# A change to a kernel

A Trainium2 kernel in Tile. Each change is traced through the code before it is run; then its result is given, and at the end why.

## The inputs

The reference program's inputs, by name, type and shape:

~~~text
L0_attn_x: float32 [4, 1024, 128]
L0_attn_W_in: float32 [128, 512]
L0_attn_conv_w: float32 [256, 4]
L0_attn_conv_b: float32 [256]
L0_attn_W_xproj: float32 [256, 40]
L0_attn_W_dt: float32 [8, 256]
L0_attn_b_dt: float32 [256]
L0_attn_A_log: float32 [256, 16]
L0_attn_D: float32 [256]
L0_attn_W_out: float32 [256, 128]
L0_ffn_wg: float32 [128, 8]
L0_ffn_w1: float32 [8, 128, 512]
L0_ffn_b1: float32 [8, 512]
L0_ffn_w2: float32 [8, 512, 128]
L0_ffn_b2: float32 [8, 128]
L1_attn_Wq: float32 [128, 128]
L1_attn_Wk: float32 [128, 128]
L1_attn_Wv: float32 [128, 128]
L1_attn_Wo: float32 [128, 128]
L1_attn_Wf1: float32 [128, 8]
L1_attn_Wf2: float32 [8, 128]
L1_attn_Wg1: float32 [128, 8]
L1_attn_Wg2: float32 [8, 128]
L1_attn_norm_weight: float32 [128]
L1_ffn_phi_w: float32 [2048, 128]
L1_ffn_phi_b: float32 [2048]
L1_ffn_expert_w: float32 [64, 128, 128]
L1_ffn_expert_b: float32 [64, 128]
~~~

## The kernel

This version passes the check below. Parts that the changes do not touch are left out, as marked.

~~~python
from contextlib import ExitStack
import concourse.bass as bass
import concourse.tile as tile
from concourse import mybir
from concourse._compat import with_exitstack
from concourse.masks import make_identity, make_upper_triangular
F32 = mybir.dt.float32
I32 = mybir.dt.int32
BF16 = mybir.dt.bfloat16
AF = mybir.ActivationFunctionType
ALU = mybir.AluOpType
AX = mybir.AxisListType
PSUM = bass.MemoryType.PSUM
DRAM = bass.MemoryType.DRAM
P = 128
B, S, D = 4, 1024, 128
T = B * S
NT = T // P
EPS = 1e-5
E, K, H, CAP = 8, 2, 512, 1024
NHC = H // P
NSLOT = E * CAP
NSB = NSLOT // P
DI, DS, DC, DR = 256, 16, 4, 8
NC = DI // P
XO = (0, 32, 64)
POOL_STATES = frozenset(n for n in range(DS) if n * 6 % DS >= 6)
NE, PS = 64, 32
NS = NE * PS
NSC = NS // P
NH, HD = 16, 8
GO = 32
ENGINES = {
# ... lines 34 to 36 left out
COLS = {}
# ... lines 38 to 48 left out
NCOLS = _n
@with_exitstack
def macaron_kernel(ctx: ExitStack, tc: tile.TileContext, a: dict, out: bass.AP):
    nc = tc.nc
    const = ctx.enter_context(tc.tile_pool(name="const", bufs=1))
    small = ctx.enter_context(tc.tile_pool(name="small", bufs=2))
    dram = ctx.enter_context(tc.tile_pool(name="dram", bufs=1, space=DRAM))
    x = const.tile([P, NT, D], F32, name="x")
# ... lines 57 to 59 left out
    def load(name, shape, pool=const, eng=nc.scalar):
        t = pool.tile(shape, F32, name=name, tag=name)
        eng.dma_start(out=t, in_=a[name])
        return t
    cols = load("cols", [P, NCOLS])
    wg = load("wg", [D, E])
    ident = const.tile([P, P], F32, name="ident")
    make_identity(nc, ident)
    eps_t = const.tile([P, 1], F32, name="eps_t")
    nc.gpsimd.memset(eps_t, EPS)
    half_t = const.tile([P, 1], F32, name="half_t")
    nc.gpsimd.memset(half_t, -0.5)
    y2_d = dram.tile([K * T + NSLOT, D], F32, name="y2_d")
    zero = const.tile([P, 512], F32, name="zero")
# ... lines 74 to 80 left out
    def ln_begin(tag):
        return (
            const.tile([P, NT, 2], F32, name=f"mv{tag}"),
            const.tile([P, NT], F32, name=f"rstd{tag}"),
            const.tile([P, NT], F32, name=f"nmr{tag}"),
        )
    def ln_stats(ln, j0, n=4):
        for j in range(j0, j0 + n):
            st = small.tile([P, 6], F32, name="st", bufs=4)
            nc.vector.bn_stats(st, x[:, j, :])
            nc.vector.bn_aggr(ln[0][:, j, :], st)
        nc.vector.tensor_scalar(
            ln[1][:, j0 : j0 + n], ln[0][:, j0 : j0 + n, 1], EPS, None, ALU.add
        )
    def ln_root(ln, j0, n=4):
        mv, rstd, nmr = ln
        js = slice(j0, j0 + n)
        nc.gpsimd.tensor_tensor(
            rstd[:, js], rstd[:, js], half_t.to_broadcast([P, n]), ALU.pow
        )
        nc.vector.scalar_tensor_tensor(
            nmr[:, js], mv[:, js, 0], -1.0, rstd[:, js], ALU.mult, ALU.mult
        )
    def ln_group(ln, j0):
        ln_stats(ln, j0)
        ln_root(ln, j0)
    def ln_apply(dst, j, ln):
        _, rstd, nmr = ln
        nc.scalar.activation(
            dst, x[:, j, :], AF.Identity, bias=nmr[:, j : j + 1], scale=rstd[:, j : j + 1]
        )
    def moe_layer(w1, w2, b2, tag, ln, after):
        xn_d = dram.tile([T, D], F32, name=f"xn_d{tag}")
        with ExitStack() as s:
            rp = s.enter_context(tc.tile_pool(name=f"route{tag}", bufs=1))
            src = rp.tile([P, NSB], I32, name="src")
            dest = rp.tile([P, NSB], I32, name="dest")
            gate = rp.tile([P, K, NT], F32, name="gate")
            with ExitStack() as s1:
                tp = s1.enter_context(tc.tile_pool(name=f"rtmp{tag}", bufs=1))
                wk = s1.enter_context(tc.tile_pool(name=f"rwork{tag}", bufs=4))
                ps = s1.enter_context(tc.tile_pool(name=f"rps{tag}", bufs=2, space=PSUM))
                ps1 = s1.enter_context(tc.tile_pool(name=f"rps1{tag}", bufs=1, space=PSUM))
                def iota(name, shape, pattern, base=0, mult=0, dtype=F32):
                    t = tp.tile(shape, dtype, name=name)
                    nc.gpsimd.iota(
                        t, pattern, base=base, channel_multiplier=mult,
                        allow_small_or_imprecise_dtypes=True,
                    )
                    return t
                tri_f = tp.tile([P, P], F32, name="tri_f")
                make_upper_triangular(nc, tri_f, val=1.0, diag=False)
                tri = tp.tile([P, P], BF16, name="tri")
                nc.gpsimd.tensor_copy(tri, tri_f)
                colp = ps1.tile([P, P], F32, name="colp")
                ones = tp.tile([P, P], BF16, name="ones")
# ... lines 137 to 142 left out
                keep = tp.tile([P, E, K * NT], F32, name="keep")
                nc.gpsimd.memset(keep, 1.0)
                nc.gpsimd.memset(keep[:, :, 0:1], 0.0)
                mask = tp.tile([P, E, 1 + K * NT], BF16, name="mask")
# ... lines 147 to 150 left out
                m = tp.tile([P, K, NT], F32, name="m")
                t1 = tp.tile([P, NT], F32, name="t1")
                end = tp.tile([P, K, NT], F32, name="end")
                sc = tp.tile([P, NT, E], F32, name="sc")
                eq = tp.tile([P, NT, E], F32, name="eq")
# ... lines 156 to 180 left out
                for j in range(0, NT, 4):
                    if j % 8 == 0:
                        lg = ps.tile([P, 8, E], F32, name="lg")
                    xn = wk.tile([P, 4, D], F32, name="xn")
                    pt = ps.tile([P, 4, P], F32, name="pt")
# ... lines 186 to 189 left out
                    xT = wk.tile([P, 4, P], F32, name="xT")
# ... lines 191 to 197 left out
                C = K * NT
                tot = ps1.tile([P, E * C], F32, name="tot")
                nc.tensor.matmul(tot, ones, mask[:, :, 0:C], start=True, stop=True)
                pre = ps1.tile([P, E * C], F32, name="pre")
                nc.tensor.matmul(pre, tri, mask[:, :, 1:], start=True, stop=True)
                pos = tp.tile([P, E * C], F32, name="pos")
# ... lines 204 to 209 left out
                slot = tp.tile([P, C], F32, name="slot")
# ... lines 211 to 214 left out
                full = tp.tile([P, C], F32, name="full")
                nc.vector.tensor_tensor(full, slot, end_f, ALU.is_ge)
                slot_i = tp.tile([P, C], I32, name="slot_i")
# ... lines 218 to 220 left out
                hl_i = tp.tile([P, 2, C], I32, name="hl_i")
                nc.vector.tensor_scalar(hl_i[:, 0, :], slot_i, P - 1, None, ALU.bitwise_and)
                nc.vector.tensor_scalar(hl_i[:, 1, :], slot_i, 7, None, ALU.logical_shift_right)
                hl = tp.tile([P, 2, C], BF16, name="hl")
                nc.vector.tensor_copy(hl, hl_i)
                inv = ps1.tile([P, 2, NSB], F32, name="inv")
                W = 8
                for c0 in range(0, C, W):
                    cs = slice(c0, c0 + W)
                    lo = wk.tile([P, W, P], BF16, name="lo")
# ... lines 231 to 235 left out
                    hi = wk.tile(hb, BF16, name="hi")
# ... lines 237 to 240 left out
                    hv = wk.tile([P, W, 2, NSB], BF16, name="hv")
# ... lines 242 to 250 left out
                none = tp.tile([P, NSB], F32, name="none")
                nc.vector.tensor_scalar(none, inv[:, 1, :], 0.0, None, ALU.is_equal)
                nc.vector.tensor_tensor(none, none, spare, ALU.mult)
                row = tp.tile([P, NSB], F32, name="row")
# ... lines 255 to 260 left out
                d = tp.tile([P, NT], F32, name="d")
                nc.gpsimd.tensor_tensor(d, m[:, 1, :], m[:, 0, :], ALU.subtract)
                nc.scalar.activation(d, d, AF.Exp)
                g1 = tp.tile([P, NT], F32, name="g1")
# ... lines 265 to 270 left out
            with ExitStack() as s1:
                gp = s1.enter_context(tc.tile_pool(name=f"gath{tag}", bufs=16))
                wk = s1.enter_context(tc.tile_pool(name=f"ework{tag}", bufs=2))
                yp = s1.enter_context(tc.tile_pool(name=f"ey{tag}", bufs=3))
                ps = s1.enter_context(tc.tile_pool(name=f"eps{tag}", bufs=2, space=PSUM))
                psh = s1.enter_context(tc.tile_pool(name=f"epsh{tag}", bufs=3, space=PSUM))
                NBLK = NSB // 4
                gs, dTs, hTs, eos = {}, {}, {}, {}
                spacer = wk.tile([P, 1], F32, name="spacer")
                def gather(c):
                    gs[c] = gp.tile([P, D], F32, name="g")
                    nc.gpsimd.indirect_dma_start(
                        out=gs[c], out_offset=None, in_=xn_d,
                        in_offset=bass.IndirectOffsetOnAxis(ap=src[:, c : c + 1], axis=0),
                    )
                def scatter(c):
                    d = nc.gpsimd.indirect_dma_start(
                        out=y2_d,
                        out_offset=bass.IndirectOffsetOnAxis(ap=dest[:, c : c + 1], axis=0),
                        in_=eos[c // 4][:, c % 4, :], in_offset=None,
                    )
                    tc.declare_no_dep(d.ins, group=f"rows{tag}", reason="rows of their own")
                    tc.add_to_no_dep_group(f"rows{tag}", d.ins)
                def turn(blk):
                    pt = ps.tile([P, 4, P], F32, name="pt")
                    for i in range(4):
                        nc.tensor.transpose(pt[:, i, :], gs.pop(blk * 4 + i), ident)
                    dTs[blk] = wk.tile([P, 4 * P], F32, name="dT")
                    nc.vector.tensor_copy(dTs[blk], pt.rearrange("p i q -> p (i q)"))
                def hidden(blk):
                    e = blk * 4 * P // CAP
                    dT = dTs.pop(blk)
                    hT = hTs[blk] = wk.tile([P, NHC, 4 * P], F32, name="hT")
                    for hc in range(NHC):
                        ph = psh.tile([P, 4 * P], F32, name="ph")
# ... lines 306 to 312 left out
                def output(blk):
                    e = blk * 4 * P // CAP
                    hT = hTs.pop(blk)
                    po = ps.tile([P, 4, D], F32, name="po")
# ... lines 317 to 322 left out
                    eos[blk] = wk.tile([P, 4, D], F32, name="eo", bufs=4)
# ... lines 324 to 326 left out
                AHEAD = 3
# ... lines 328 to 347 left out
                for j in range(0, NT, 4):
                    y = yp.tile([P, K, 4, D], F32, name="y")
# ... lines 350 to 364 left out
    def mamba_layer(ln, ln_next):
        HB = 512
        NJ = HB // P
        bc_d = dram.tile([B, 2, 2, DS, HB], F32, name="bc_d")
        with ExitStack() as s:
            wp = s.enter_context(tc.tile_pool(name="mw", bufs=1))
            xp = s.enter_context(tc.tile_pool(name="mx", bufs=2))
            bp = s.enter_context(tc.tile_pool(name="mb", bufs=2))
            tp = s.enter_context(tc.tile_pool(name="mtmp", bufs=2))
            wk = s.enter_context(tc.tile_pool(name="mwork", bufs=4))
            ps = s.enter_context(tc.tile_pool(name="mps", bufs=1, space=PSUM))
            psb = s.enter_context(tc.tile_pool(name="mpsb", bufs=1, space=PSUM))
            psa = s.enter_context(tc.tile_pool(name="mpsa", bufs=4, space=PSUM))
            psy = s.enter_context(tc.tile_pool(name="mpsy", bufs=1, space=PSUM))
            w_in = load("w_in", [D, 2 * DI], wp)
            w_x = load("w_x", [P, NC, XO[2] + DS], wp)
            w_dt = load("w_dt", [DR, DI], wp)
            w_out = load("w_out", [P, NC, D], wp)
            cw = wp.tile([P, DC, DI], F32, name="cw")
            nc.scalar.dma_start(
                out=cw.rearrange("p k c -> p (k c)"), in_=a["conv_wT"].partition_broadcast(P)
            )
            for k in range(DC):
                nc.vector.tensor_tensor(cw[:, k, :], cw[:, k, :], w_in[:, :DI], ALU.mult)
            def col(name, c):
                i = COLS[name].start + c
                return cols[:, i : i + 1]
            A = wp.tile([P, NC * DS], F32, name="A")
            nc.scalar.activation(A, cols[:, COLS["A_log"]], AF.Exp)
            nc.vector.tensor_scalar(A, A, -1.0, None, ALU.mult)
            dg = wp.tile([P, NC, P], F32, name="dg")
            for c in range(NC):
                nc.vector.tensor_scalar(dg[:, c, :], ident, col("D", c), None, ALU.mult)
            xTs = {}
            def prologue(b, h, r, ps=ps, tag="mm"):
                if h == 0:
                    xTs[b] = xp.tile([P, DC - 1 + S], F32, name="xT")
                    nc.gpsimd.memset(xTs[b][:, 0 : DC - 1], 0.0)
                r.update(b=b, h=h)
                xT = xTs[b]
                o = DC - 1 + h * HB
                xns = []
                for i in range(NJ):
                    g = b * (S // P) + h * NJ + i
                    xn = wk.tile([P, D], F32, name="xn")
                    ln_apply(xn, g, ln)
                    xns.append(xn)
                yield
                pt = ps.tile([P, NJ, P], F32, name="pt", tag=tag)
                for i in range(NJ):
                    nc.tensor.transpose(pt[:, i, :], xns[i], ident)
                yield
                nc.scalar.copy(xT[:, o : o + HB], pt.rearrange("p i q -> p (i q)"))
                yield
                zs = bp.tile([P, NC, HB], F32, name="zs")
                uc = bp.tile([P, NC, HB], F32, name="uc")
                pu = None
                for q in range(2 * NC + 1):
                    old, c = pu, q % NC
                    if q > 0:
                        if q <= NC:
                            nc.scalar.activation(
                                uc[:, q - 1, :], old, AF.Identity, bias=col("conv_b", q - 1)
                            )
                        else:
                            nc.scalar.copy(zs[:, q - 1 - NC, :], old)
                    if q < 2 * NC:
                        pu = ps.tile([P, HB], F32, name="pu", tag=tag)
                    if q < NC:
                        for k in range(DC):
                            nc.tensor.matmul(
                                pu, cw[:, k, c * P : (c + 1) * P],
# ... lines 437 to 445 left out
                nc.scalar.activation(uc, uc, AF.Silu)
                nc.scalar.activation(zs, zs, AF.Silu)
                yield
                dbc = r["dbc"] = bp.tile([XO[2] + DS, HB], F32, name="dbc")
                pp = ps.tile([P, HB], F32, name="pp", tag=tag)
                for c in range(NC):
# ... lines 452 to 454 left out
                    )
                yield
                nc.scalar.copy(dbc, pp[: XO[2] + DS, :])
                for i in range(2):
# ... lines 459 to 461 left out
                delta = bp.tile([P, HB, NC], F32, name="delta")
                du = bp.tile([P, HB, NC], F32, name="du")
                e = tp.tile([P, HB, NC], F32, name="e")
                pd = None
                for c in range(NC + 1):
                    if c > 0:
# ... lines 468 to 473 left out
                    if c < NC:
                        pd = ps.tile([P, HB], F32, name="pd", tag=tag)
# ... lines 476 to 478 left out
                        )
                    yield
                nc.scalar.activation(e, e, AF.Exp, scale=-1.0)
                w = tp.tile([P, HB, NC], F32, name="w")
                nc.scalar.activation(w, e, AF.Identity, bias=one_t)
                yield
                l = tp.tile([P, HB, NC], F32, name="l")
                nc.scalar.activation(l, w, AF.Ln)
                nc.vector.scalar_tensor_tensor(w, w, -1.0, e, ALU.add, ALU.subtract)
                yield
                nc.vector.tensor_tensor(l, l, w, ALU.subtract)
# ... lines 490 to 492 left out
                )
                r.update(zs=zs, uc=uc, delta=delta, du=du)
                yield
            one_t = wp.tile([P, 1], F32, name="one_t")
            nc.gpsimd.memset(one_t, 1.0)
            NG = 4
            carry = {}
            def fetch(r, n):
                b, h = r["b"], r["h"]
                if n % NG == 0:
                    r["C", n // NG] = wk.tile([P, NG, HB], F32, name="Cs", bufs=3)
# ... lines 504 to 507 left out
                if n in POOL_STATES:
                    r["B", n] = wk.tile([P, HB], F32, name="Bs")
# ... lines 510 to 512 left out
                else:
                    r["B", n] = psb.tile([P, HB], F32, name="pb")
# ... lines 515 to 520 left out
            def feed(r, n):
                eng = nc.gpsimd if n in POOL_STATES else nc.vector
                dBu = r["dBu", n] = wk.tile([P, HB, NC], F32, name="dBu")
                eng.tensor_tensor(
                    dBu, r["du"], r.pop(("B", n)).unsqueeze(2).to_broadcast([P, HB, NC]),
                    ALU.mult,
                )
            def decay(r, n):
                for c in range(NC):
                    dA = r["dA", n, c] = psa.tile([P, HB], F32, name="dA")
                    nc.scalar.activation(
                        dA, r["delta"][:, :, c], AF.Exp,
                        scale=A[:, c * DS + n : c * DS + n + 1],
                    )
            def scan(r, n):
                b, h = r["b"], r["h"]
                dBu = r.pop(("dBu", n))
                hst = r["h", n] = wk.tile([P, HB, NC], F32, name="hst")
                for c in range(NC):
                    nc.vector.tensor_tensor_scan(
                        hst[:, :, c], r.pop(("dA", n, c)), dBu[:, :, c],
                        0.0 if h == 0 else carry[b][:, c, n : n + 1],
                        ALU.mult, ALU.add,
                    )
            def keep(r, n):
                b = r["b"]
                if r["h"] == 0:
                    if n == 0:
                        carry[b] = xp.tile([P, NC, DS], F32, name="carry")
                    nc.scalar.copy(carry[b][:, :, n], r["h", n][:, HB - 1, :])
            def times_c(r, n):
                hc = r["hc", n] = wk.tile([P, HB, NC], F32, name="hc", bufs=3)
                Cs = r["C", n // NG][:, n % NG, :]
                nc.gpsimd.tensor_tensor(
                    hc, r.pop(("h", n)), Cs.unsqueeze(2).to_broadcast([P, HB, NC]), ALU.mult
                )
            def sums(r, n):
                if n == 0:
                    r["py"] = psy.tile([P, NC, HB], F32, name="py")
# ... lines 560 to 569 left out
            def epilogue(r):
                zs = r["zs"]
                nc.vector.tensor_tensor(zs, zs, r["py"], ALU.mult)
                yield
                po = ps.tile([P, NJ, D], F32, name="po", tag="mm")
                for i in range(NJ):
                    for c in range(NC):
                        nc.tensor.matmul(
                            po[:, i, :], zs[:, c, i * P : (i + 1) * P], w_out[:, c, :],
                            start=(c == 0), stop=(c == NC - 1),
                        )
                yield
                yield
                jj = r["b"] * (S // P) + r["h"] * NJ
                nc.vector.tensor_tensor(
                    x[:, jj : jj + NJ, :], x[:, jj : jj + NJ, :], po, ALU.add
                )
                yield
                ln_stats(ln_next, jj, NJ)
                yield
            halves = [(b, h) for b in range(B) for h in range(2)]
            rs = [{} for _ in halves]
            units = [(i, n) for i in range(len(halves)) for n in range(DS)]
            def at(f, k):
                if 0 <= k < len(units):
                    f(rs[units[k][0]], units[k][1])
            with tc.manual_schedule(engines=ENGINES):
                for _ in prologue(*halves[0], rs[0], psa, "dA"):
                    pass
                for k in range(3):
# ... lines 600 to 604 left out
                LEAD = 2
                ahead, behind = iter(()), iter(())
                for k in range(-LEAD, len(units) + 7):
                    if k % DS == DS - LEAD and (k + LEAD) // DS + 1 < len(rs):
                        i = (k + LEAD) // DS + 1
                        ahead = prologue(*halves[i], rs[i])
                    if k < 0:
                        next(ahead, None)
                        continue
                    if k > DS and k % DS == 2:
                        behind = epilogue(rs[k // DS - 1])
                    next(behind, None)
                    at(fetch, k + 3)
                    at(scan, k)
# ... lines 619 to 623 left out
                    next(ahead, None)
    MAX_B = 8.0
    MAX_N2 = 2.0
    def soft_weights(pool):
        phiN = load("phiT", [D, NS], pool)
        pbc = pool.tile([P, NSC], F32, name="pbc")
        flag = pool.tile([1, 1], I32, name="flag")
        with (
            tc.tile_pool(name="fold", bufs=2) as wk,
            tc.tile_pool(name="foldp", bufs=2, space=PSUM) as ps,
        ):
            pb = wk.tile([NSC, P], F32, name="pb", bufs=1)
            nc.scalar.dma_start(out=pb, in_=a["phib"].rearrange("(c p) -> c p", p=P))
            ones = wk.tile([P, P], F32, name="ones", bufs=1)
            nc.gpsimd.memset(ones, 1.0)
            n2 = wk.tile([P, NS // 512], F32, name="n2", bufs=1)
            for q in range(NS // 512):
                qs = slice(q * 512, (q + 1) * 512)
                sq = wk.tile([P, 512], F32, name="sq")
                nc.scalar.activation(sq, phiN[:, qs], AF.Square)
                pn = ps.tile([P, 512], F32, name="pn")
                nc.tensor.matmul(pn, ones, sq, start=True, stop=True)
                nc.vector.tensor_reduce(n2[:, q : q + 1], pn, AX.X, ALU.max)
                pr = ps.tile([P, 512], F32, name="pr")
# ... lines 648 to 652 left out
            pt = ps.tile([P, 512], F32, name="pt", tag="pn")
            nc.tensor.transpose(pt[:, :NSC], pb, ident[:NSC, :NSC])
            nc.scalar.copy(pbc, pt[:, :NSC])
            ab = wk.tile([P, 1], F32, name="ab", bufs=1)
# ... lines 657 to 660 left out
            pc = ps.tile([P, 512], F32, name="pc", tag="pr")
            nc.tensor.matmul(pc[:, 0:1], ones, ab, start=True, stop=True)
            nm = wk.tile([P, 1], F32, name="nm", bufs=1)
# ... lines 664 to 668 left out
            pb_d = dram.tile([1, NS], F32, name="pb_d")
# ... lines 670 to 672 left out
    def expert_weights(pool):
        ew = load("ew", [D, NE, D], pool)
        eb = pool.tile([P, NSC, D], F32, name="eb")
        for g in range(4):
            nc.scalar.dma_start(
                out=eb[g * PS : (g + 1) * PS, :, :].rearrange("p c d -> p (c d)"),
                in_=a["eb"][g].partition_broadcast(PS),
            )
        return ew, eb
    def group_sum(pool):
        smod = pool.tile([P, 4, PS], F32, name="smod")
        sm0 = pool.tile([P, PS], F32, name="sm0")
        nc.vector.tensor_reduce(
            sm0, ident.rearrange("p (g s) -> p s g", s=PS), AX.X, ALU.add
        )
        nc.vector.tensor_copy(smod, sm0.unsqueeze(1).to_broadcast([P, 4, PS]))
        return smod
    def soft_bounded(phiN, phiM, pbc, ew, eb, tag, ln, after=None, last=False):
        TB = 512
        HS = NS // 2
        NG = HS // PS
        NK = 2 * NT
        NQ = NS // 512
        CS = NSC // 2
        NB = T // TB
        out_v = out.rearrange("b (j p) d -> p (b j) d", p=P)
        with ExitStack() as s:
            sp = s.enter_context(tc.tile_pool(name=f"soft{tag}", bufs=1))
            xnp = s.enter_context(tc.tile_pool(name=f"sxn{tag}", bufs=3))
            ep = s.enter_context(tc.tile_pool(name=f"sep{tag}", bufs=3))
            dp = s.enter_context(tc.tile_pool(name=f"sdp{tag}", bufs=4))
            lp = s.enter_context(tc.tile_pool(name=f"slp{tag}", bufs=15))
            wk = s.enter_context(tc.tile_pool(name=f"swk{tag}", bufs=4))
            psl = s.enter_context(tc.tile_pool(name=f"spl{tag}", bufs=2, space=PSUM))
            psm = s.enter_context(tc.tile_pool(name=f"spm{tag}", bufs=4, space=PSUM))
            xT = sp.tile([P, T], F32, name="xT")
            nc.gpsimd.memset(xT[96:P, :], 1.0)
            yt = sp.tile([P, NSC, D], F32, name="yt")
            nmh = sp.tile([P, NT, 2], F32, name="nmh")
            nm = sp.tile([P, NT], F32, name="nm")
            nm_d = dram.tile([1, T], F32, name=f"nm_d{tag}")
            smod = group_sum(sp)
            xns, pts, ls, exs, sms, dms, px = {}, {}, {}, {}, {}, {}, {}
            def norm(j):
                g, i = divmod(j, 4)
                if i == 0:
                    xns[g] = xnp.tile([P, 4, D], F32, name="xn")
                ln_apply(xns[g][:, i, :], j, ln)
            def turn(g):
                pts[g] = psl.tile([P, HS], F32, name="pt", tag="l")
                for i in range(4):
                    nc.tensor.transpose(
                        pts[g][:, i * P : (i + 1) * P], xns[g][:, i, :], ident
                    )
            def take(g):
                nc.scalar.copy(
                    xT[: D - 1, g * TB : (g + 1) * TB], pts.pop(g)[: D - 1, :TB]
                )
            def logits(k):
                j, hf = divmod(k, 2)
                l = ls[k] = psl.tile([P, HS], F32, name="l", tag="l")
                for q in range(2):
                    o = hf * HS + q * 512
                    nc.tensor.matmul(
                        l[:, q * 512 : (q + 1) * 512], xT[:, j * P : (j + 1) * P],
                        phiN[:, o : o + 512], start=True, stop=True,
                    )
                nc.vector.tensor_reduce(nmh[:, j, hf : hf + 1], l, AX.X, ALU.min)
            def expo(k):
                j, hf = divmod(k, 2)
                exs[k] = ep.tile([P, NG, PS], F32, name="ex", tag="e")
                nc.scalar.activation(
                    exs[k].rearrange("p n s -> p (n s)"), ls.pop(k), AF.Exp,
                    bias=nmh[:, j, hf : hf + 1], scale=-1.0,
                )
            def total(k):
                sm = sms[k] = wk.tile([P, NG], F32, name="sm")
                nc.vector.tensor_reduce(sm, exs[k], AX.X, ALU.add)
                nc.vector.reciprocal(sm, sm)
            def weigh(k):
                dms[k] = dp.tile([P, NG, PS], F32, name="dm", tag="d")
                nc.gpsimd.tensor_tensor(
                    dms[k], exs.pop(k), sms.pop(k).unsqueeze(2).to_broadcast([P, NG, PS]),
                    ALU.mult,
                )
            def spread(k):
                j, hf = divmod(k, 2)
                dmf = dms.pop(k).rearrange("p n s -> p (n s)")
                for q in range(2):
                    if j == 0:
                        px[hf * 2 + q] = psm.tile([P, 512], F32, name="px", tag="m")
                    nc.tensor.matmul(
                        px[hf * 2 + q], xns[j // 4][:, j % 4, :],
                        dmf[:, q * 512 : (q + 1) * 512],
                        start=(j == 0), stop=(j == NT - 1),
                    )
            def maxima(j0, n):
                js = slice(j0, j0 + n)
                nc.vector.tensor_reduce(nm[:, js], nmh[:, js, :], AX.X, ALU.min)
                pt = psl.tile([P, HS], F32, name="pt", tag="l")
                nc.tensor.transpose(pt[:n, :P], nm[:, js], ident)
                mr = wk.tile([NT, P], F32, name="mr", bufs=2)
                nc.scalar.copy(mr[:n, :], pt[:n, :P])
                ts = slice(j0 * P, (j0 + n) * P)
                nc.sync.dma_start(
                    out=nm_d[:, ts].rearrange("o (j p) -> (o j) p", p=P), in_=mr[:n, :]
                )
                nc.sync.dma_start(out=xT[D - 1 : D, ts], in_=nm_d[:, ts])
            mids = [{} for _ in range(NQ)]
            def mid_a(q):
                r = mids[q]
                xs = ep.tile([P, 4, P], F32, name="xs", tag="e")
# ... lines 785 to 788 left out
                pt = r["pt"] = psm.tile([P, 4, P], F32, name="pt", tag="m")
                for i in range(4):
                    nc.tensor.transpose(pt[:, i, :], xs[:, i, :], ident)
                mv = wk.tile([P, 4, 2], F32, name="smv")
                for i in range(4):
                    st = small.tile([P, 6], F32, name="st", bufs=4)
                    nc.vector.bn_stats(st, pt[:, i, :])
                    nc.vector.bn_aggr(mv[:, i, :], st)
                rs = r["rs"] = wk.tile([P, 4], F32, name="srs")
                nc.vector.tensor_scalar(rs, mv[:, :, 1], EPS, None, ALU.add)
                nc.gpsimd.tensor_tensor(rs, rs, half_t.to_broadcast([P, 4]), ALU.pow)
                nr = r["nr"] = wk.tile([P, 4], F32, name="snr")
                nc.vector.scalar_tensor_tensor(nr, mv[:, :, 0], -1.0, rs, ALU.mult, ALU.mult)
            def mid_b(q):
                r = mids[q]
                th = dp.tile([P, 4, P], F32, name="th", tag="d")
# ... lines 805 to 809 left out
                pt = psm.tile([P, 4, P], F32, name="pt", tag="m")
                for i in range(4):
                    nc.tensor.transpose(pt[:, i, :], th[:, i, :], ident)
                r["xq"] = dp.tile([P, 4 * P], F32, name="xq", tag="d")
                nc.vector.tensor_copy(r["xq"], pt.rearrange("p i q -> p (i q)"))
            def mid_c(q):
                c = q * 4
                pe = psm.tile([P, 4, D], F32, name="pe", tag="m")
# ... lines 818 to 828 left out
            def clogits(u):
                t, c = divmod(u, CS)
                pl = pls[u] = psl.tile([P, 2, TB], F32, name="pl", tag="l")
                for i in range(2):
                    nc.tensor.matmul(
                        pl[:, i, :], phiM[:, (2 * c + i) * P : (2 * c + i + 1) * P],
                        xT[:, t * TB : (t + 1) * TB], start=True, stop=True,
                    )
            def cexpo(u):
                t, c = divmod(u, CS)
                pl = pls.pop(u)
                L = Ls[u] = lp.tile([P, 2, TB], F32, name="L")
# ... lines 841 to 845 left out
                if c == 1:
                    accs[t] = ep.tile([P, 2, TB], F32, name="acc", tag="e")
# ... lines 848 to 850 left out
                if c == CS - 1:
                    acc = accs[t]
                    accs[t] = dp.tile([P, TB], F32, name="acc1", tag="d")
                    nc.gpsimd.tensor_tensor(accs[t], acc[:, 0, :], acc[:, 1, :], ALU.add)
            def denom(t):
                pd = psm.tile([P, TB], F32, name="pd", tag="m")
                nc.tensor.matmul(
                    pd, smod.rearrange("p g s -> p (g s)"), accs.pop(t), start=True, stop=True
                )
                rds[t] = psm.tile([P, TB], F32, name="rd", tag="m")
                nc.vector.reciprocal(rds[t], pd)
            def cweigh(u):
                t = u // CS
                nc.vector.tensor_tensor(
                    Ls[u], Ls[u], rds[t].unsqueeze(1).to_broadcast([P, 2, TB]), ALU.mult
                )
            def mix(u):
                t, c = divmod(u, CS)
                if c == 0:
                    pys[t] = psm.tile([P, TB], F32, name="py", tag="m")
                L = Ls.pop(u)
# ... lines 872 to 876 left out
                if c == CS - 1:
                    yTs[t] = dp.tile([P, TB], F32, name="yT", tag="d")
                    nc.scalar.copy(yTs[t], pys.pop(t))
            def finish(t):
                po = psm.tile([P, 4, P], F32, name="po", tag="m")
                yT = yTs.pop(t)
                for i in range(4):
                    nc.tensor.transpose(po[:, i, :], yT[:, i * P : (i + 1) * P], ident)
                x4 = x[:, t * 4 : t * 4 + 4, :]
                nc.vector.scalar_tensor_tensor(x4, po, 0.5, x4, ALU.mult, ALU.add)
                if after:
                    after(t * 4)
                if last:
                    nc.sync.dma_start(out=out_v[:, t * 4 : t * 4 + 4, :], in_=x4)
            LAG = 3
            SEAM = 3
            WL, XL = 10, 12
# ... lines 894 to 936 left out
    def soft_layer(phiT, ew, eb, tag, ln, after=None, last=False):
        with ExitStack() as s:
            sp = s.enter_context(tc.tile_pool(name=f"soft{tag}", bufs=1))
            xT = sp.tile([P, T], F32, name="xT")
            nc.gpsimd.memset(xT[96:P, :], 1.0)
            yt = sp.tile([P, NSC, D], F32, name="yt")
            mp = sp.tile([P, NT, PS], F32, name="mp")
            smod = group_sum(sp)
            with ExitStack() as s1:
                mid = s1.enter_context(tc.tile_pool(name=f"smid{tag}", bufs=1))
                xs = mid.tile([P, NS], F32, name="xs")
                with ExitStack() as s2:
                    d1 = s2.enter_context(tc.tile_pool(name=f"sd{tag}", bufs=3))
                    xnp = s2.enter_context(tc.tile_pool(name=f"sxn{tag}", bufs=3))
                    psx = s2.enter_context(
                        tc.tile_pool(name=f"spsx{tag}", bufs=1, space=PSUM)
                    )
                    ps = s2.enter_context(
                        tc.tile_pool(name=f"sps{tag}", bufs=2, space=PSUM)
                    )
                    px = psx.tile([P, NS], F32, name="px")
                    HS = NS // 2
                    NG = HS // PS
                    bc = [P, NG, PS]
                    for j0 in range(0, NT, 4):
                        xn = xnp.tile([P, 4, D], F32, name="xn")
                        pt = ps.tile([P, HS], F32, name="pt", tag="l")
# ... lines 964 to 972 left out
                        for i in range(4):
                            j = j0 + i
                            mh = d1.tile([P, 2, PS], F32, name="mh")
                            for hf in range(2):
                                l = ps.tile([P, HS], F32, name="l", tag="l")
# ... lines 978 to 985 left out
                                mx = d1.tile([P, NG], F32, name="mx")
                                nc.vector.tensor_reduce(mx, l3, AX.X, ALU.max)
                                ex = d1.tile([P, NG, PS], F32, name="ex")
# ... lines 989 to 995 left out
                                tr = d1.tile([P, NG, PS // 2], F32, name="tr")
# ... lines 997 to 1002 left out
                                sm = d1.tile([P, NG], F32, name="sm")
                                nc.vector.tensor_reduce(sm, tr[:, :, :w], AX.X, ALU.add)
                                nc.vector.reciprocal(sm, sm)
                                dm = d1.tile([P, NG, PS], F32, name="dm")
# ... lines 1007 to 1025 left out
                ps = s1.enter_context(tc.tile_pool(name=f"smps{tag}", bufs=2, space=PSUM))
                xt = mid.tile([P, NSC, D], F32, name="xt")
                smv = mid.tile([P, NSC, 2], F32, name="smv")
                for c in range(0, NSC, 4):
                    pt = ps.tile([P, 4, P], F32, name="pt")
# ... lines 1031 to 1035 left out
                    for i in range(4):
                        st = small.tile([P, 6], F32, name="st", bufs=4)
                        nc.vector.bn_stats(st, xt[:, c + i, :])
                        nc.vector.bn_aggr(smv[:, c + i, :], st)
                srs = mid.tile([P, NSC], F32, name="srs")
                nc.scalar.activation(srs, smv[:, :, 1], AF.Sqrt, bias=eps_t)
                nc.vector.reciprocal(srs, srs)
                for c in range(0, NSC, 4):
                    pt = ps.tile([P, 4, P], F32, name="pt")
# ... lines 1045 to 1053 left out
                    xq = mid.tile([P, 4 * P], F32, name="xq", bufs=2)
                    nc.vector.tensor_copy(xq, pt.rearrange("p i q -> p (i q)"))
                    pe = ps.tile([P, 4, D], F32, name="pe")
# ... lines 1057 to 1066 left out
            with ExitStack() as s1:
                lp = s1.enter_context(tc.tile_pool(name=f"sl{tag}", bufs=2))
                wk = s1.enter_context(tc.tile_pool(name=f"swk{tag}", bufs=2))
                psl = s1.enter_context(tc.tile_pool(name=f"spl{tag}", bufs=2, space=PSUM))
                psm = s1.enter_context(tc.tile_pool(name=f"spm{tag}", bufs=2, space=PSUM))
                psy = s1.enter_context(tc.tile_pool(name=f"spy{tag}", bufs=2, space=PSUM))
                TB = 512
                out_v = out.rearrange("b (j p) d -> p (b j) d", p=P)
                def logits(t):
                    ts = slice(t * TB, (t + 1) * TB)
                    mr = wk.tile([P, 4, 4, PS], F32, name="mr")
# ... lines 1078 to 1080 left out
                    pm = psm.tile([P, TB], F32, name="pm", tag="m")
# ... lines 1082 to 1087 left out
                    mb = wk.tile([P, TB], F32, name="mb")
                    nc.scalar.copy(mb, pm)
                    L = lp.tile([P, NSC, TB], F32, name="L")
                    acc = wk.tile([P, 2, TB], F32, name="acc")
                    for c in range(0, NSC, 2):
                        pl = psl.tile([P, 2, TB], F32, name="pl")
# ... lines 1094 to 1108 left out
                def mix(t, L, acc):
                    pd = psm.tile([P, TB], F32, name="pd", tag="m")
# ... lines 1111 to 1115 left out
                    rd = psm.tile([P, TB], F32, name="rd", tag="m")
                    nc.vector.reciprocal(rd, pd)
                    py = psy.tile([P, TB], F32, name="py")
# ... lines 1119 to 1128 left out
                    yT = wk.tile([P, TB], F32, name="yT")
                    nc.scalar.copy(yT, py)
                    po = psy.tile([P, 4, P], F32, name="po", tag="py")
# ... lines 1132 to 1146 left out
    def gla_layer(ln, ln_next):
        with ExitStack() as s:
            wp = s.enter_context(tc.tile_pool(name="gw", bufs=1))
            bp = s.enter_context(tc.tile_pool(name="gb", bufs=2))
            wk = s.enter_context(tc.tile_pool(name="gwork", bufs=2))
            ps = s.enter_context(tc.tile_pool(name="gps", bufs=2, space=PSUM))
            psv = s.enter_context(tc.tile_pool(name="gpsv", bufs=2, space=PSUM))
            pso = s.enter_context(tc.tile_pool(name="gpso", bufs=2, space=PSUM))
# ... lines 1155 to 1158 left out
            blk = wp.tile([P, NH, HD], F32, name="blk")
# ... lines 1160 to 1168 left out
            sel = wp.tile([P, 2, 2, NH], F32, name="sel")
# ... lines 1170 to 1172 left out
            bsrc = wp.tile([P, 2, HD // 2, 2, NH], F32, name="bsrc")
# ... lines 1174 to 1179 left out
            spread_w = wp.tile([P, 2, P], F32, name="spread_w")
            ph = ps.tile([P, 4, P], F32, name="ph", tag="mm")
# ... lines 1182 to 1186 left out
            hsel = wp.tile([P, 32], F32, name="hsel")
# ... lines 1188 to 1191 left out
            hq = wp.tile([P, 4, 4, 32], F32, name="hq")
            nc.gpsimd.memset(hq, 0.0)
            hback = wp.tile([P, 4, P], F32, name="hback")
            ph = ps.tile([P, 4, P], F32, name="ph", tag="mm")
# ... lines 1196 to 1202 left out
            HB = 512
            NJ = HB // P
            NV = 2
            steps = [(p, i) for p in range(2) for i in range(0, HD // 2, NV)]
            halves = [(b, h) for b in range(B) for h in range(2)]
            NU = len(steps)
            rs = [{} for _ in halves]
            sts, qss, pvs = {}, {}, {}
            def prologue(u):
                r = rs[u]
                j0 = u * NJ
                pt = ps.tile([P, NJ, P], F32, name="pt", tag="mm")
                for i in range(NJ):
                    g = j0 + i
                    xn = wk.tile([P, D], F32, name="xn", bufs=4)
                    ln_apply(xn, g, ln)
                    nc.tensor.transpose(pt[:, i, :], xn, ident)
                xT = bp.tile([P, HB], F32, name="xT")
                nc.scalar.copy(xT, pt.rearrange("p i q -> p (i q)"))
                yield
                qkv = r["qkv"] = bp.tile([P, 3, HB], F32, name="qkv")
                for i in range(2):
                    pq = ps.tile([P, HB], F32, name="pq", tag="mm")
                    nc.tensor.matmul(pq, wqkv[:, i, :], xT, start=True, stop=True)
                    nc.scalar.activation(qkv[:, i, :], pq, AF.Silu)
                yield
                pq = ps.tile([P, HB], F32, name="pq", tag="mm")
                nc.tensor.matmul(pq, wqkv[:, 2, :], xT, start=True, stop=True)
                nc.scalar.copy(qkv[:, 2, :], pq)
                p1 = ps.tile([P, HB], F32, name="p1", tag="mm")
                nc.tensor.matmul(p1[: GO + HD, :], wfg1, xT, start=True, stop=True)
                lr = bp.tile([GO + HD, HB], F32, name="lr")
                nc.scalar.copy(lr, p1[: GO + HD, :])
                yield
                fg = r["fg"] = bp.tile([P, 2, HB], F32, name="fg", bufs=3)
                for i, o in enumerate((0, GO)):
                    p2 = ps.tile([P, HB], F32, name="p2", tag="mm")
                    nc.tensor.matmul(
                        p2, wfg2[o : o + HD, :], lr[o : o + HD, :], start=True, stop=True
                    )
                    nc.scalar.activation(fg[:, i, :], p2, AF.Sigmoid)
                yield
            def spread(k):
                p, i0 = steps[k % NU]
                pvs[k] = psv.tile([P, NV, HB], F32, name="pv")
                for i in range(NV):
                    qd = slice((i0 + i) * 32, (i0 + i + 1) * 32)
                    nc.tensor.matmul(
                        pvs[k][:, i, :], spread_w[qd, p, :], rs[k // NU]["qkv"][qd, 2, :],
                        start=True, stop=True,
                    )
            def times_k(k):
                nc.vector.tensor_tensor(
                    pvs[k], pvs[k],
                    rs[k // NU]["qkv"][:, 1, :].unsqueeze(1).to_broadcast([P, NV, HB]),
                    ALU.mult,
                )
            def scan(k):
                r = rs[k // NU]
                kv = pvs.pop(k)
                st = sts[k] = wk.tile([P, NV, HB], F32, name="st", bufs=NU + 2)
                for i in range(NV):
                    nc.vector.tensor_tensor_scan(
                        st[:, i, :], r["fg"][:, 0, :], kv[:, i, :],
                        0.0 if halves[k // NU][1] == 0 else sts[k - NU][:, i, HB - 1 : HB],
                        ALU.mult, ALU.add,
                    )
            def times_q(k):
                qss[k] = wk.tile([P, NV, HB], F32, name="qs", bufs=3)
                nc.gpsimd.tensor_tensor(
                    qss[k], sts[k],
                    rs[k // NU]["qkv"][:, 0, :].unsqueeze(1).to_broadcast([P, NV, HB]),
                    ALU.mult,
                )
            def sums(k):
                r = rs[k // NU]
                p, i0 = steps[k % NU]
                if k % NU == 0:
                    r["po"] = pso.tile([P, HB], F32, name="po")
                qs = qss.pop(k)
                for i in range(NV):
                    nc.tensor.matmul(
                        r["po"][(i0 + i) * 32 : (i0 + i + 1) * 32, :],
                        sel[:, p, :, :].rearrange("e r h -> e (r h)"), qs[:, i, :],
                        start=(p == 0), stop=(p == 1),
                    )
            def epilogue(u):
                r = rs[u]
                og = wk.tile([P, HB], F32, name="og")
# ... lines 1292 to 1294 left out
                sq = wk.tile([P, HB], F32, name="sq")
                nc.scalar.activation(sq, og, AF.Square)
                pm = ps.tile([P, P], F32, name="pm", tag="mm")
# ... lines 1298 to 1302 left out
                rn = wk.tile([P, P], F32, name="rn")
# ... lines 1304 to 1306 left out
                pr = ps.tile([P, HB], F32, name="pr", tag="mm")
# ... lines 1308 to 1313 left out
                py = ps.tile([P, NJ, D], F32, name="py", tag="mm")
# ... lines 1315 to 1324 left out
            NK = NU * len(halves)
# ... lines 1326 to 1347 left out
    def moe(tag, ln, after):
        with ExitStack() as s:
            wpool = s.enter_context(tc.tile_pool(name=f"moew{tag}", bufs=1))
            w1 = load("w1", [D, E, H], wpool, nc.sync)
            w2 = load("w2", [P, E, NHC, D], wpool, nc.sync)
            b2 = wpool.tile([P, E, D], F32, name="b2")
            nc.sync.dma_start(
                out=b2.rearrange("p e d -> p (e d)"), in_=a["b2"].partition_broadcast(P)
            )
            moe_layer(w1, w2, b2, tag, ln, after)
# ... lines 1358 to 1361 left out
    spool = ctx.enter_context(tc.tile_pool(name="softw", bufs=1, side="right"))
    phiN, pbc, flag = soft_weights(spool)
    mamba_layer(lns[1], lns[2])
    spool2 = ctx.enter_context(tc.tile_pool(name="softw2", bufs=1, side="right"))
# ... lines 1366 to 1369 left out
    def rest(soft):
        soft("a", lns[3], lambda j: ln_group(lns[4], j))
        gla_layer(lns[4], lns[5])
        for j in range(0, NT, 16):
            ln_root(lns[5], j, 16)
        soft("b", lns[5], last=True)
    bounded = nc.values_load(flag, min_val=0, max_val=1)
    with tc.If(bounded > 0) as cmp:
        with tc.tile_pool(name="softm", bufs=1) as pool:
            phiM = pool.tile([D, NS], F32, name="phiM")
            nc.scalar.copy(phiM, phiN)
            mone = pool.tile([1, 512], F32, name="mone")
# ... lines 1382 to 1390 left out
def kernel(**inputs):
# ... lines 1392 to 1396 left out
    def per_partition(v):
        v = v.reshape((-1, P) + v.shape[1:])
        return np.moveaxis(v, 1, 0).reshape(P, -1)
    def vh(v, axis=0):
        v = np.moveaxis(v, axis, 0)
        v = v.reshape((NH, HD) + v.shape[1:]).swapaxes(0, 1).reshape(v.shape)
        return np.moveaxis(v, 0, axis)
# ... lines 1404 to 1443 left out
    args = {
        n[3:]: nc.dram_tensor(
# ... lines 1446 to 1449 left out
    out = nc.dram_tensor("out", (B, S, D), F32, kind="ExternalOutput").ap()
# ... lines 1451 to 1455 left out
~~~

## The check

Each version is built for the chip and then run in the instruction-level simulator with its race detector on. The run must end, and the outputs must be finite and agree with the reference within bounds. A version can fail by a data race, a semaphore race, a deadlock, NaN or inf, wrong values, a read of memory that it has not written, or a refusal by the build. The simulator fills memory that was never written with NaN and refuses most reads of bytes that still belong to an earlier tile. Tile gives a tile its slot at its first write; tiles of one tag take their slots in the order in which the code first writes them, while other ready work may be reordered; a deadlock over slots is found when the kernel is built. The race detector takes semaphore waits and drains, with what follows from them, as order. Queue order serves between TensorE's matmuls and transposes, except in the row-tile case below; on another engine it does not order a compute instruction's write after an earlier compute instruction's read, whatever the distance. It also counts as data races, when nothing orders them, two engines on one PSUM bank and 32-partition quadrant, reads included; two matmuls from different row tiles of one tiling mode into one bank and quadrant; and two Pool instructions in which different Q7 cores both read or both write the same 16 partitions, the cores being counted from each operand's start partition. A wait on an engine's compute instruction covers its earlier compute instructions. Most reads of SBUF or PSUM bytes last written under another tensor's name are refused, padding included.

## Change 1, to the kernel above

~~~diff
--- before.py
+++ after.py
@@ -395,13 +395,12 @@
             dg = wp.tile([P, NC, P], F32, name="dg")
             for c in range(NC):
                 nc.vector.tensor_scalar(dg[:, c, :], ident, col("D", c), None, ALU.mult)
-            xTs = {}
+            xTs = [wp.tile([P, DC - 1 + S], F32, name=f"xT{i}") for i in range(2)]
+            for t in xTs:
+                nc.gpsimd.memset(t[:, 0 : DC - 1], 0.0)
             def prologue(b, h, r, ps=ps, tag="mm"):
-                if h == 0:
-                    xTs[b] = xp.tile([P, DC - 1 + S], F32, name="xT")
-                    nc.gpsimd.memset(xTs[b][:, 0 : DC - 1], 0.0)
                 r.update(b=b, h=h)
-                xT = xTs[b]
+                xT = xTs[b % 2]
                 o = DC - 1 + h * HB
                 xns = []
                 for i in range(NJ):
@@ -410,13 +409,14 @@
                     ln_apply(xn, g, ln)
                     xns.append(xn)
                 yield
+                yield
                 pt = ps.tile([P, NJ, P], F32, name="pt", tag=tag)
                 for i in range(NJ):
                     nc.tensor.transpose(pt[:, i, :], xns[i], ident)
                 yield
                 nc.scalar.copy(xT[:, o : o + HB], pt.rearrange("p i q -> p (i q)"))
                 yield
-                zs = bp.tile([P, NC, HB], F32, name="zs")
+                zs = bp.tile([P, NC, HB], F32, name="zs", bufs=3)
                 uc = bp.tile([P, NC, HB], F32, name="uc")
                 pu = None
                 for q in range(2 * NC + 1):
@@ -459,6 +459,7 @@
                     nc.sync.dma_start(
                         out=bc_d[b, h, i], in_=dbc[XO[1 + i] : XO[1 + i] + DS, :]
                     )
+                yield
                 delta = bp.tile([P, HB, NC], F32, name="delta")
                 du = bp.tile([P, HB, NC], F32, name="du")
                 e = tp.tile([P, HB, NC], F32, name="e")
@@ -484,9 +485,10 @@
                 yield
                 l = tp.tile([P, HB, NC], F32, name="l")
                 nc.scalar.activation(l, w, AF.Ln)
+                yield
                 nc.vector.scalar_tensor_tensor(w, w, -1.0, e, ALU.add, ALU.subtract)
-                yield
                 nc.vector.tensor_tensor(l, l, w, ALU.subtract)
+                yield
                 nc.vector.tensor_tensor(delta, delta, l, ALU.add)
                 nc.vector.tensor_tensor(
                     du, delta, uc.rearrange("p c t -> p t c"), ALU.mult
@@ -571,6 +573,7 @@
                 zs = r["zs"]
                 nc.vector.tensor_tensor(zs, zs, r["py"], ALU.mult)
                 yield
+                yield
                 po = ps.tile([P, NJ, D], F32, name="po", tag="mm")
                 for i in range(NJ):
                     for c in range(NC):
@@ -578,7 +581,6 @@
                             po[:, i, :], zs[:, c, i * P : (i + 1) * P], w_out[:, c, :],
                             start=(c == 0), stop=(c == NC - 1),
                         )
-                yield
                 yield
                 jj = r["b"] * (S // P) + r["h"] * NJ
                 nc.vector.tensor_tensor(
@@ -602,12 +604,12 @@
                 at(feed, 1)
                 at(decay, 0)
                 at(decay, 1)
-                LEAD = 2
-                ahead, behind = iter(()), iter(())
+                LEAD = 5
+                ahead, old, behind = (iter(()) for _ in range(3))
                 for k in range(-LEAD, len(units) + 7):
                     if k % DS == DS - LEAD and (k + LEAD) // DS + 1 < len(rs):
                         i = (k + LEAD) // DS + 1
-                        ahead = prologue(*halves[i], rs[i])
+                        old, ahead = ahead, prologue(*halves[i], rs[i])
                     if k < 0:
                         next(ahead, None)
                         continue
@@ -621,6 +623,7 @@
                     at(times_c, k - 1)
                     at(feed, k + 2)
                     at(sums, k - 2)
+                    next(old, None)
                     next(ahead, None)
     MAX_B = 8.0
     MAX_N2 = 2.0
~~~

### Trace

1. Hunks in order.
 - (a) `xTs` becomes two `wp` tiles `xT0`/`xT1` whose first 3 columns are memset once; `prologue` uses `xTs[b % 2]`.
 - (b) An empty stage is added before the transposes into `pt` (tag "mm").
 - (c) `zs` goes to `bufs=3`.
 - (d) A yield follows the `bc_d` DMAs.
 - (e) The tail after `Ln` is split differently (tiles `w`, `l`, `delta`, `du`).
 - (f) `epilogue` has one yield moved from after the `po` matmuls to before them.
 - (g) `LEAD` goes from 2 to 5, and an `old` generator is kept beside `ahead`.
 - (h) `next(old, None)` is called before `next(ahead, None)`.

2. Hunk (a), bytes before first read. `xT[:, 0:3]` is written by `nc.gpsimd.memset(t[:, 0 : DC - 1], 0.0)` under the same tile name. The copies write from `o = 3 + h*512`, so columns 3..514 for h=0 and 515..1026 for h=1. None touches 0..2, so the zeros last for all four batches. For h=1 the taps reach back to column 512, which the h=0 prologue wrote. The width is 1027, so the last column written is 1026. All is in bounds.

3. Does reuse of `xT0` by b=2 overwrite live data? Its first write is the stage-4 copy of half 4. The last readers of b=0 are the matmuls of the `q` loop of half 1, more than 40 units earlier. The tiles are tracked, so the ScalarE write also waits on those TensorE reads. An instance of `xT` no longer needs a fresh slot. Closed by dependency tracking on the named tile.

4. Stage count of `prologue`. Lines 437-445 are partly left out; a yield per `q` is assumed. The new stages are: S1 `ln_apply`, S2 empty, S3 `pt`, S4 copy, S5-S9 q=0..4, S10 Silu, S11 `pp`, S12 `dbc` and DMA, S13-S15 c=0..2, S16 Exp and `w`, S17 Ln, S18 two subtracts, S19 `delta`/`du`. The old version has 16 stages starting at k%16=14, so it ends at 13. The new one has 19 starting at 11, and 11+18=29, so it ends at 13 too.

5. Does the generator for half i finish before its first consumer? `feed(k+2)` reaches n=0 at k%16=14, one trip after S19. `fetch(k+3)` reaches n=0 at 13 and reads `bc_d`, stored at k%16=6 (S12). `r["du"]` and `r["b"]` therefore exist, with no KeyError.

6. Run of the `old` handover. At k=-5, `-5 % 16 = 11`, which equals DS-LEAD, and (0)//16+1=1, so half 1 starts. Trips -5..-1 run S1-S5 and trips 0..10 run S6-S16. At k=11, i=2; `old` takes half 1 and runs S17, S18, S19 at 11, 12, 13, while the new generator runs S1, S2, S3. A middle trip, k=43: i=4, and half 3 moves to `old`. The last start is k=91, i=7; half 6 finishes in `old` at 93. At k=107 the value is 8, which is not below `len(rs)`=8, so half 7 remains in `ahead` and ends at 109. Nothing is dropped.

7. Single slot "mm" in PSUM (`ps`, bufs=1). Per half: `pt` is written at 13 and read at 14; `pu` q0..q3 are written at 15, 0, 1, 2 and the last is read at 3; `po` is written at 4 and read at 5; `pp` is written at 5 and read at 6; `pd` is written at 7, 8 and last read at 9. At k=5 `next(behind)` issues the add before `ahead` issues `pp`, so the slot wait has an earlier reader. S17-S19 in `old` use no PSUM. Each tile's reader is issued before the next tile's first write, including the ScalarE read of `old` before the next `pu` in the `q` loop. No slot cycle appears.

8. `zs` slots. Half i+1 first writes `zs` at S8 (q=3), k%16=2 of half i. Half i-1 multiplies it at 2 and reads it for `po` at 4. Half i holds another. That is three live tiles, and `bufs=3` matches. The next request comes 16 trips later, after the `po` reads. With two buffers ScalarE would block; with three it does not.

9. `uc` slots, bufs=2. Half i+1 first writes at S6, k%16=0 of half i, taking the slot of half i-1. Its `du` reader ran long before. The other reader is presumably the `dg` product in `sums`, whose lines are left out. If that matmul sits at n=0 it was issued at k%16=2 of half i-1 and the slot is free. If it sat at n=15, it would be issued at k%16=1, after the TensorE `pu` q1 that waits for the blocked activation, and a cycle would arise. The printed lines do not decide it. `if n == 0:` opening `py` is where such a starting product could fit, but this stays open.

10. Other rotating tiles. `delta` and `du` of half i+1 are written at 8..9 and 13; the readers of half i-1 ended before or around the start of half i. `dbc` is written at 6. `e`, `w`, `l` have two buffers each, and successive generators do not use them together, since `ahead` is only at S1-S3 while `old` finishes. `xn` has four tiles per prologue and four slots; the next set comes 16 trips later.

11. Hunk (e). The ScalarE `Ln` reads `w`, then VectorE rewrites `w` in place; that write after a read on another engine is tracked, as is the in-order chain `w`, `l`, `delta`, `du` on VectorE, where the Trainium skill's vector page says a same-engine read after write needs a semaphore. Tile supplies these waits. The operations are unchanged, so operand legality is unchanged.

12. Epilogue and loop end. Its five stages run at 2..6: multiply, empty, `po`, add, stats. The last one starts at k=130 and ends at 134, the last trip of `range(-5, 135)`. `py` of half i is first written by `sums` at k%16=2, after `next(behind)` issued the multiply that reads the previous one.

13. Space. `xT` moves between pools at the same size, 2 × 4108 B; `zs` adds 4096 B per partition. Printed Mamba tiles total about 160 KiB, the constants about 22 KiB and `softw` about 8 KiB, near 190 KiB against about 208 KiB usable, with some unseen tiles. The margin is wider than 5 KiB on what is printed.

14. Weighing. The schedule arithmetic ends exactly on the consumers, the `mm` slot has no crossing, and the riskiest new access, `zs` of half i+1 against the epilogue of half i-1, is closed by `bufs=3`. The remaining risk is a deadlock through `uc` if its hidden reader comes late. The forecast is a pass.

Verdict before the run: it passes the check (chance of passing: 83 in 100).

### Result

The version passed the check. It also gave the right result on a Trainium2 chip.

## Why change 1 passed

A near version deadlocked:

~~~text
DeadlockException: Deadlock detected!
Tile zs_2514 (needed by I-2581, InstTensorCopy from kernel.py::430) is waiting for a slot of tag 'zs' (without tag= or offset=, a tile's tag is its name) of pool 'mb' (bufs=2); all of that tag's slots are held by zs_2106, zs_2189.
Tile pu_2582 (needed by I-2583, InstMatmult from kernel.py::441) is waiting for a slot of tag 'mm' of pool 'mps' (bufs=1); all of that tag's slots are held by pu_2560.
Tile Bs_2737 (needed by I-2738, InstDMACopy from kernel.py::512) is waiting for a slot of tag 'Bs' (without tag= or offset=, a tile's tag is its name) of pool 'mwork' (bufs=4); all of that tag's slots are held by Bs_2609, Bs_2661, Bs_2679, Bs_2720.
[cut]
~~~

From that version to this one:

~~~diff
--- before.py
+++ after.py
@@ -417,5 +417,5 @@
                 nc.scalar.copy(xT[:, o : o + HB], pt.rearrange("p i q -> p (i q)"))
                 yield
-                zs = bp.tile([P, NC, HB], F32, name="zs")
+                zs = bp.tile([P, NC, HB], F32, name="zs", bufs=3)
                 uc = bp.tile([P, NC, HB], F32, name="uc")
                 pu = None
~~~

The riskiest place is the lifetime of `zs`. By the stage count (a yield per `q` is assumed, since those lines are left out), the prologue of half i+1 first writes `zs` at `k % 16 == 2` of half i. The epilogue of half i-1 starts on that trip, and its `po` matmuls come at `k % 16 == 4`. Half i still holds its own `zs`. Three tiles are live, and `zs = bp.tile([P, NC, HB], F32, name="zs", bufs=3)` holds them.

The near version lacks only that `bufs=3`. Its message names `zs_2514` waiting while `zs_2106` and `zs_2189` hold both slots, and `pu_2582` waiting for the single `mm` slot held by `pu_2560`. The likely ring is this: the blocked copy into `zs` is the reader that would free `pu_2560`, the next `pu` waits for it, and the `po` matmuls that would free the oldest `zs` come later on TensorE and need the same slot. The `Bs` entry is likely downstream.

The rule, from the check's text and the message, is that tiles of one tag take their slots in code order and a slot ring stops the build. In the starting kernel two slots sufficed: with `LEAD = 2` the first `zs` write fell at `k % 16 == 4`, after `po` at 3.

The trace in hindsight. Step 8 decided it: three live `zs` tiles, matched by `bufs=3`. It said that with two buffers ScalarE would block, but did not follow this to the `mm` slot and back to `po`; the message shows the `zs` and `mm` waits of that likely ring, though it does not name `po`. Recounted: 19 stages from 11 end at 13; the last prologue starts at k=91 and ends at 109; the last epilogue runs 130 to 134.

Step 4 rested on an assumed yield per `q`. Step 9 left the reader of `uc` in `sums` open; the build's success settles that no slot ring arises there, though not which unit holds that reader. That the tiles of step 13 fit is settled too, since the build accepted them, though not the total itself. The separate chip run gave the right result.

To carry over. When a software pipeline's lead grows, recount for each rotating tag how many tiles are live between the new first write and the last reader, and check whether a blocked write also holds a single PSUM slot that this last reader's instruction needs.
